# A change to a kernel

A Trainium2 kernel in raw Bass. Each change is traced through the code before it is run; then its result is given, and at the end why.

## The inputs

The reference program's inputs, by name, type and shape:

~~~text
x: float32 [2, 512, 128]
ctx_1024: float32 [2, 32, 128]
mask_BxS2_bf1: bool [2, 32]
g_xattn: float32 [1]
g_ffn: float32 [1]
L0_xattn_ln_x_g: float32 [128]
L0_xattn_ln_x_b: float32 [128]
L0_xattn_ln_l_g: float32 [128]
L0_xattn_ln_l_b: float32 [128]
L0_xattn_qn_g: float32 [64]
L0_xattn_kn_g: float32 [64]
L0_xattn_Wq: float32 [128, 1024]
L0_xattn_Wkv: float32 [128, 2048]
L0_xattn_Wout: float32 [1024, 128]
L0_xattn_bout: float32 [128]
L0_ffn_kernel_router_DE: float32 [128, 8]
L0_ffn_kernel_gating_EDF: float32 [8, 128, 256]
L0_ffn_kernel_up_EDF: float32 [8, 128, 256]
L0_ffn_kernel_down_EFD: float32 [8, 256, 128]
~~~

## The kernel

This version passes the check below. Parts that the changes do not touch are left out, as marked.

~~~python
from contextlib import ExitStack
import concourse.bass as bass
from concourse import mybir
P = 128
F32 = mybir.dt.float32
F32R = mybir.dt.float32r
F16 = mybir.dt.float16
BF16 = mybir.dt.bfloat16
U8 = mybir.dt.uint8
ALU = mybir.AluOpType
ACT = mybir.ActivationFunctionType
AX_X = mybir.AxisListType.X
# ... lines 13 to 16 left out
def flamingo_gated_block(nc, x, ctx_in, mask, g_xattn, g_ffn, ln_x_g, ln_x_b, ln_l_g, ln_l_b, qn_g, kn_g,
                         Wq, Wkv, Wout, bout, router, w_gate, w_up, w_down, out):
    B, N, D = x.shape
    C = ctx_in.shape[1]
    DH = qn_g.shape[0]
    INNER = Wq.shape[1]
    H = INNER // DH
    HG = 4
    NG = H // HG
    GC = HG * DH
    QT = N // P
    T = B * QT
# ... lines 29 to 35 left out
    E, _, F = w_gate.shape
    FC = F // P
    W3 = 3 * GC
    with ExitStack() as ctx:
        def sb(name, shape, dt):
            return ctx.enter_context(nc.sbuf_tensor(name, shape, dt))
        def ps(name, shape, dt):
            return ctx.enter_context(nc.psum_tensor(name, shape, dt))
        def sem(name):
            return ctx.enter_context(nc.semaphore(name))
        scores = [ps(f"scores{k}", [P, 1024], F32) for k in range(2)]
        turned = ps("turned", [P, 512], F32)
        attn_o = ps("attn_o", [P, 512], F32)
        proj_qk = ps("proj_qk", [P, 512], F32)
        proj_v = ps("proj_v", [P, 512], F32)
        x_sb = sb("x_sb", [P, T, D], F32)
        ctx_sb = sb("ctx_sb", [B * C, D], F32)
# ... lines 53 to 55 left out
        bout_b = sb("bout_b", [P, D], F32)
        gates = sb("gates", [P, 2], F32)
        gates_t = sb("gates_t", [P, 2], F32)
        mask_u8 = sb("mask_u8", [1, B * C], U8)
        mask_row = sb("mask_row", [1, B * C], BF16)
        ones_row = sb("ones_row", [1, P], BF16)
        ident = sb("ident", [P, P], F32)
# ... lines 63 to 73 stand in the diff
        stats = sb("stats", [P, T + 1, 6], F32)
        moments = sb("moments", [P, T + 1, 2], F32)
        ln_v = sb("ln_v", [P, 8, QT], F32)
        ln_l = sb("ln_l", [P, 8, QT], F32)
        ln_e = sb("ln_e", [P, 8, QT], F32)
        ln_t = sb("ln_t", [P, 8, 3, QT], F32)
# ... lines 80 to 89 stand in the diff
        rms_l = sb("rms_l", [P, 2, 8], F32)
        rms_e = sb("rms_e", [P, 2, 8], F32)
# ... lines 92 to 95 left out
        v_ctx = [sb(f"v_ctx{k}", [C, HG, 2, DH], F16) for k in range(B)]
        q_st = [sb(f"q_st{k}", [P, HG, N], F16) for k in range(B)]
# ... lines 98 to 107 left out
        probs_c = [sb(f"probs_c{k}", [P, HG * C], F32) for k in range(2)]
# ... lines 109 to 111 left out
        o_sb = sb("o_sb", [P, T * INNER], F32)
        oT = [q_st[k][:, :, :].rearrange("p h n -> p (h n)").bitcast(F32) for k in range(2)]
        spare = [probs[k][:, :, :].rearrange("p h n -> p (h n)") for k in range(2)]
# ... lines 115 to 129 stand in the diff
        x_in, ctx_inn, gains_in = sem("x_in"), sem("ctx_inn"), sem("gains_in")
        x_in2 = sem("x_in2")
        w0_in, w_in, rest_in, moe_in = sem("w0_in"), sem("w_in"), sem("rest_in"), sem("moe_in")
# ... lines 133 to 141 stand in the diff
                                                        ("rms_step", "norm_ok", "gain_ok", "qkhi_ok", "qklo_ok"))
        qkT_ok, qkst_ok, v_mm, vhi_ok, vlo_ok = (sem(n) for n in ("qkT_ok", "qkst_ok", "v_mm", "vhi_ok", "vlo_ok"))
        ksw_ok, vbd_ok = sem("ksw_ok"), sem("vbd_ok")
        s_ok, max_ok, exp_ok, pT_ok, raw_ok, phi_ok, plo_ok, pv_ok = (sem(n) for n in (
            "s_ok", "max_ok", "exp_ok", "pT_ok", "raw_ok", "phi_ok", "plo_ok", "pv_ok"))
# ... lines 147 to 158 stand in the diff
                if per * i + c > 0:
                    eng.wait_ge(s, per * i + c)
            else:
                eng.wait_ge(s, i * per + max(c, 1))
        FIRST = 9
        QK_SLOT = [-7, -4, -1, 2, 5]
        V_SLOT = [2, 5, 8, 11, 14]
        T_SLOT = [s + 7 for s in QK_SLOT]
# ... lines 167 to 173 stand in the diff
        def qk_bank(i, u, t):
            return (scores[1][:, 512:1024], scores[0][:, 0:512], scores[0][:, 512:1024], scores[1][:, 0:512],
                    proj_qk[:, :])[t] if is_first(i, u) else proj_qk[:, :]
        def turn_bank(i, u, t):
            return ((attn_o, turned)[t % 2] if is_first(i, u) else proj_v)[:, :].bitcast(F16)
        def is_item(i, n):
            return not isinstance(i, int) or 0 <= PER * i + n < ITEMS
        def units_at(i, n):
            for u, s in ((n // UNIT + 1, n % UNIT), (n // UNIT + 2, n % UNIT - UNIT)):
                if s >= QK_SLOT[0] and (not isinstance(i, int) or 0 <= B * i + u < UNITS):
                    yield u, s
        def tiles_at(i, n, slots, lag):
            for u, s in units_at(i, n):
                for t, at in enumerate(slots):
# ... lines 188 to 191 left out
        def run_slots(eng, slot):
            for n in range(FIRST_QK[0], FIRST):
                slot(0, n)
            with eng.Fori(0, NG - 1) as i:
                for n in range(FIRST, FIRST + PER):
                    slot(i, n)
            for n in range(FIRST, PER + 8):
                slot(NG - 1, n)
        def rows_cols(t):
            return (C, GC) if t == 0 else (P, 0)
# ... lines 202 to 209 left out
        GP = PER // HG
        CH_B0A, CH_CTX, CH_B0B, CH_B1A, CH_B1B, CH_2A, CH_2B = range(7)
# ... lines 212 to 229 stand in the diff
        OUT_SLOT = [22, 25, 28, 31]
        NORM_SLOT = OUT_SLOT[-1] + 4
        def turned_o(j):
            return proj_v[:, 0:HALF] if j < 2 * QT else scores[j % 4 // 2][:, j % 2 * 512:j % 2 * 512 + HALF]
        def oT_half(j):
            return oT[0 if j < 2 * QT else j // 2 % 2][:, j % 2 * HALF:(j % 2 + 1) * HALF]
        def y_bank(t):
            return (proj_qk if t < QT or t % 2 == 0 else proj_v)[:, 0:D]
        def out_step(i, n, lag):
            return [t for t in range(QT) if isinstance(i, int) and i == NG - 1 and n == OUT_SLOT[t] + lag]
# ... lines 240 to 246 stand in the diff
            x_v = x.rearrange("b (t p) d -> p (b t) d", p=P)
            sp.dma_start(x_sb[:, 0:QT, :], x_v[:, 0:QT, :]).then_inc(x_in, 16)
            wq_v = Wq.rearrange("d (g c) -> d g c", g=NG)
            wkv_v = Wkv.rearrange("d (k g c) -> d k g c", k=2, g=NG)
            w_v = wqkv[:, :].rearrange("p (g k c) -> p g k c", g=NG, k=3)
            for k, g in enumerate((ln_l_g, ln_l_b, ln_x_g, ln_x_b)):
                sp.dma_start(gains[:, k:k + 1], g.unsqueeze(1)).then_inc(gains_in, 16)
            sp.dma_start(w_v[:, 0, 0, :], wq_v[:, 0, :]).then_inc(w0_in, 16)
            sp.dma_start(w_v[:, 0, 1:3, :], wkv_v[:, :, 0, :]).then_inc(w0_in, 16)
            sp.dma_start(x_sb[:, QT:T, :], x_v[:, QT:T, :]).then_inc(x_in2, 16)
# ... lines 257 to 259 left out
            sp.dma_start(w_v[:, 1:NG, 0, :], wq_v[:, 1:NG, :]).then_inc(w_in, 16)
            sp.dma_start(w_v[:, 1:NG, 1, :], wkv_v[:, 0, 1:NG, :]).then_inc(w_in, 16)
            sp.dma_start(w_v[:, 1:NG, 2, :], wkv_v[:, 1, 1:NG, :]).then_inc(w_in, 16)
            sp.dma_start(bout_b[:, :], bout.partition_broadcast(P)).then_inc(rest_in, 16)
            sp.dma_start(wr[:, :], router).then_inc(rest_in, 16)
            sp.dma_start(wout[:, :, :], Wout.rearrange("(c p) d -> p c d", p=P)).then_inc(rest_in, 16)
            sp.dma_start(wg[:, :].rearrange("p (e f) -> p e f", e=E), w_gate.rearrange("e d f -> d e f")).then_inc(moe_in, 16)
            sp.dma_start(wu[:, :].rearrange("p (e f) -> p e f", e=E), w_up.rearrange("e d f -> d e f")).then_inc(moe_in, 16)
            sp.dma_start(wd[:, :].rearrange("p (e c d) -> p e c d", e=E, c=FC),
                         w_down.rearrange("e (c p) d -> p e c d", p=P)).then_inc(moe_in, 16)
            def slot(i, n):
                for u, t, tau in tiles_at(i, n, V_SLOT, 1):
                    if t == 0:
                        if isinstance(i, int):
                            need(sp, vlo_ok, i, TP, tau + 1)
                        else:
                            need(sp, o_ok, i, GP, QT * (u - 1))
                        for h in range(HG):
                            sp.dma_start(
                                v_bd[u % B][C * h:C * (h + 1), :, DH * h:DH * (h + 1)],
                                v_ctx[u % B][:, h, :, :]).then_inc(vbd_ok, 16)
                for u, t, tau in tiles_at(i, n, T_SLOT, 1):
                    if t == TILES - 1:
                        need(sp, qkst_ok, i, TP, tau + 1)
                        sp.dma_start(k_sw[u % B][0:DH, :, :], k_st[u % B][DH:P, :, :]).then_inc(ksw_ok, 16)
                        sp.dma_start(k_sw[u % B][DH:P, :, :], k_st[u % B][0:DH, :, :]).then_inc(ksw_ok, 16)
            sp.wait_ge(const_ok, 1)
            run_slots(sp, slot)
            out_v = out.rearrange("b (t p) d -> p (b t) d", p=P)
            for half in range(B):
                sp.wait_ge(y_ok, (E - 1) * B * QT + (half + 1) * QT)
                sp.dma_start(out_v[:, half * QT:(half + 1) * QT, :], x1[:, half * QT:(half + 1) * QT, :]).then_inc(out_ok, 16)
            sp.wait_ge(out_ok, 16 * B)
        @block.gpsimd
        def _(pool):
            nc.gpsimd.memset(ident[:, :], 0.0).then_inc(const_z, 1)
            nc.gpsimd.memset(ones_row[:, :], 1.0)
            for e in range(E):
                nc.gpsimd.memset(falling[:, e:e + 1], float(E - e))
# ... lines 299 to 321 stand in the diff
                        q = qk[tau % 2][:, 0:GC].rearrange("p (h d) -> p h d", d=DH)
                        nc.gpsimd.tensor_tensor(q, q, head_gain[:, :].unsqueeze(1).broadcast_to([P, HG, DH]),
                                                ALU.mult).then_inc(gain_ok, 1)
                for u, t, tau in [x for lag in (4, 5) for x in tiles_at(i, n, QK_SLOT, lag)
                                  if is_first(i, x[0]) == (lag == 4)]:
                    rows, c0 = rows_cols(t)
                    need(pool, qkhi_ok, i, TP, tau + 1)
                    hl = qk_hl[tau % 2]
                    nc.gpsimd.tensor_tensor(
                        hl[0:rows, c0 // DH:8, 1, :], qk[tau % 2][0:rows, c0:512].rearrange("p (h d) -> p h d", d=DH),
                        hl[0:rows, c0 // DH:8, 0, :], ALU.subtract).then_inc(qklo_ok, 1)
                for k, is_ctx in steps_of(i, n - 3):
                    w = P if is_ctx else 512
                    need(pool, phi_ok, i, KP, k + 1)
                    need(pool, pv_ok, i, KP, k + 1 - SPLIT)
# ... lines 337 to 352 stand in the diff
            act.dma_start(gates[:, 1:2], g_ffn.partition_broadcast(P)).then_inc(gates_in, 16)
            act.dma_start(ctx_sb[:, :], ctx_in.rearrange("b c d -> (b c) d")).then_inc(ctx_inn, 16)
            nc.scalar.preload_act_table_set("exp_and_others")
            act.wait_ge(gates_in, 32)
            nc.scalar.activation(gates_t[:, :], gates[:, :], ACT.Tanh).then_inc(gate_ok, 1)
            nc.scalar.preload_act_table_set("natural_log_exp_and_others")
            def rsqrt_start(c):
                r, n = CHAIN_ROWS[c], CHAIN_COLS[c]
                act.wait_ge(var_ok, c + 1)
# ... lines 362 to 373 stand in the diff
            def with_gain(k, bank, cols, g):
                act.wait_ge(zT_ok, k + 1)
                w = cols.stop - cols.start
                nc.scalar.activation(lnT[:, cols], bank[:, 0:w], ACT.Identity, scale=gains[:, g:g + 1],
                                     bias=gains[:, g + 1:g + 2]).then_inc(lnT_ok, 1)
            with_gain(0, turned, slice(B * N, B * N + B * C), 2)
            with_gain(1, proj_qk, slice(0, N), 0)
            rsqrt_start(CH_B1B)
            def evacuate(j):
# ... lines 383 to 386 left out
                nc.scalar.copy(oT_half(j), turned_o(j)).then_inc(oTa_ok, 1)
# ... lines 388 to 405 stand in the diff
                nc.scalar.copy(p_raw[k % RAW][:, 0:w], turned[:, 0:w]).then_inc(raw_ok, 1)
            def slot(i, n):
# ... lines 408 to 415 stand in the diff
                    g = m // HG
# ... lines 417 to 419 left out
                    nc.scalar.activation(probs[g % 2][:, m % HG, :], scores[m % 2][:, 0:KEYS], ACT.Exp,
# ... lines 421 to 453 left out
                for u, t, tau in tiles_at(i, n, T_SLOT, 1):
# ... lines 455 to 457 left out
                    if t == 0:
                        nc.scalar.copy(k_st[u % B][:, :, N:KEYS],
                                       tr[:, 512:1024].rearrange("p (h c) -> p h c", c=P)[:, :, 0:C]).then_inc(qkst_ok, 1)
                    else:
                        cols = slice((t - 1) * P, t * P)
                        nc.scalar.copy(q_st[u % B][:, :, cols], tr[:, 0:512].rearrange("p (h c) -> p h c", c=P))
                        nc.scalar.copy(k_st[u % B][:, :, cols],
# ... lines 465 to 469 left out
                        evacuate(2 * t + h)
# ... lines 471 to 478 stand in the diff
                    second_rows(0)
# ... lines 480 to 498 stand in the diff
                nc.vector.bn_stats(stats[0:rows, k, :], src).then_inc(bn_ok, 1)
            def norm_moments(k, rows, done):
                dve.wait_ge(bn_ok, done)
# ... lines 502 to 507 left out
            def rsqrt_finish(c):
# ... lines 509 to 512 left out
                link(nc.vector.tensor_tensor(a[0], e, e, ALU.mult))
                link(nc.vector.tensor_tensor(a[1], a[0], v, ALU.mult))
                link(nc.vector.tensor_scalar(a[2], a[1], -0.5, 1.5, ALU.mult, ALU.add))
                link(nc.vector.tensor_tensor(ln_r[0:r, c, 0:n], a[2], e, ALU.mult))
            def first_norm(b, c):
                tiles = range(b * QT, (b + 1) * QT)
                dve.wait_ge(x_in if b == 0 else x_in2, 16)
                done = bn[0]
# ... lines 521 to 523 left out
                for k, t in enumerate(tiles):
                    last = norm_moments(t, P, done + k + 1)
                link(last)
                nc.vector.tensor_scalar(ln_v[:, c, :], moments[:, b * QT:(b + 1) * QT, 1], LN_EPS, None,
                                        ALU.add).then_inc(var_ok, 1)
            def second_norm(b, c1, c2):
                var = moments[:, b * QT:(b + 1) * QT, 1]
                link(nc.vector.tensor_tensor(ln_t[:, c2, 0, :], ln_r[:, c1, :], ln_r[:, c1, :], ALU.mult))
                link(nc.vector.tensor_tensor(ln_t[:, c2, 1, :], ln_t[:, c2, 0, :], var, ALU.mult))
                nc.vector.tensor_scalar(ln_v[:, c2, :], ln_t[:, c2, 1, :], LN_EPS, None, ALU.add).then_inc(var_ok, 1)
            def normalise(b, c1, c2):
                link(nc.vector.tensor_tensor(ln_s[:, b * QT:(b + 1) * QT], ln_r[:, c1, :], ln_r[:, c2, :], ALU.mult))
# ... lines 536 to 547 stand in the diff
            norm_stats(T, B * C, ctx_sb[:, :])
            bn[0] += 1
            link(norm_moments(T, B * C, bn[0]))
            nc.vector.tensor_scalar(ln_v[0:B * C, CH_CTX, 0:1], moments[0:B * C, T, 1:2], LN_EPS, None,
                                    ALU.add).then_inc(var_ok, 1)
# ... lines 553 to 555 left out
            nc.vector.tensor_scalar(z[0:B * C, T, :], ctx_sb[:, :], moments[0:B * C, T, 0:1], ln_r[0:B * C, CH_CTX, 0:1],
                                    ALU.subtract, ALU.mult).then_inc(z_ok, 1)
# ... lines 558 to 565 left out
            nc.vector.scalar_tensor_tensor(out=head_gain[:, :], in0=head_gains[:, 0, :], scalar=DH ** -0.5,
# ... lines 567 to 574 stand in the diff
                dve.wait_ge(y_mm, 2 * t + 2)
                link(nc.vector.tensor_tensor(x1_t[:, t % 2, :], y_bank(t), bout_b[:, :], ALU.add))
                nc.vector.scalar_tensor_tensor(out=x1[:, t, :], in0=x1_t[:, t % 2, :], scalar=gates_t[:, 0:1],
                                               in1=x_sb[:, t, :], op0=ALU.mult, op1=ALU.add).then_inc(x1_ok, 1)
                dve.wait_ge(x1_ok, t + 1)
                norm_stats(t, P, x1[:, t, :])
                bn[0] += 1
                link(norm_moments(t, P, bn[0]))
                if t % QT == QT - 1:
                    b = t // QT
                    nc.vector.tensor_scalar(ln_v[:, CH_2A + b, :], moments[:, b * QT:(b + 1) * QT, 1], LN_EPS, None,
                                            ALU.add).then_inc(var_ok, 1)
            def second_z(b):
                for t in range(b * QT, (b + 1) * QT):
# ... lines 589 to 599 stand in the diff
                ins.then_inc(rt_step, 1)
                dve.wait_ge(rt_step, rstep[0])
            def route(b, phase):
                tok = slice(b * QT, (b + 1) * QT)
                fall = falling[:, :].unsqueeze(1).broadcast_to([P, QT, E])
                def r(k):
                    return rt[:, k, tok, :]
                def v(k):
                    return rs[:, k, tok]
                def over(k):
# ... lines 610 to 617 stand in the diff
                    dve.wait_ge(rt_exp, 2 * b + 1)
                    rlink(nc.vector.tensor_reduce(v(1), r(1), AX_X, ALU.add))
                    rlink(nc.vector.reciprocal(v(2), v(1)))
                    rlink(nc.vector.tensor_tensor(r(4), r(1), over(2), ALU.mult))
                if phase in (1, 2):
                    second = phase - 1
                    prob, a, best, pos = r(8 if second else 4), 5 + 4 * second, 6 if second else 3, 7 if second else 0
                    rlink(nc.vector.tensor_reduce(v(best), prob, AX_X, ALU.max))
                    rlink(nc.vector.tensor_tensor(r(a), prob, over(best), ALU.is_ge))
                    rlink(nc.vector.tensor_tensor(r(a + 1), r(a), fall, ALU.mult))
                    rlink(nc.vector.tensor_reduce(v(pos), r(a + 1), AX_X, ALU.max))
                    rlink(nc.vector.tensor_tensor(r(a + 2), r(a + 1), over(pos), ALU.is_equal))
                    if second:
                        nc.vector.tensor_tensor(v(4), v(6), v(3), ALU.subtract).then_inc(rt_exp_in, 1)
                    else:
                        rlink(nc.vector.scalar_tensor_tensor(out=r(8), in0=r(7), scalar=-2.0, in1=prob, op0=ALU.mult,
                                                             op1=ALU.add))
                if phase == 3:
# ... lines 636 to 642 left out
                    nc.vector.tensor_tensor(w_tok[:, tok, :], r(13), r(14), ALU.add).then_inc(w_ok, 1)
                    dve.wait_ge(w_ok, b + 1)
            def newton_step(i, n, k):
                for u, t, tau in tiles_at(i, n, QK_SLOT, 2):
# ... lines 647 to 650 left out
                    if k == 0:
                        need(dve, re_ok, i, TP, tau + 1)
                        nc.vector.tensor_tensor(a[0], e, meansq[0:rows, tau % 2, h0:8], ALU.mult).then_inc(rms_step, 1)
                    elif k == 1:
                        need(dve, rms_step, i, 3 * TP, 3 * tau + 1)
                        nc.vector.scalar_tensor_tensor(out=a[1], in0=a[0], scalar=-0.5, in1=e, op0=ALU.mult,
                                                       op1=ALU.mult).then_inc(rms_step, 1)
                    else:
                        need(dve, rms_step, i, 3 * TP, 3 * tau + 2)
# ... lines 660 to 667 stand in the diff
                    need(dve, den_ok, i, 2 * GP, 2 * g + 2)
                    if g % QT == QT - 1 and (not isinstance(i, int) or B * i + g // QT + 2 < UNITS):
# ... lines 670 to 672 left out
                    o = o_sb[:, bass.ds(i * GC + (t * INNER + (u // B) * GC), GC)].rearrange("p (h d) -> p h d", d=DH)
                    nc.vector.tensor_tensor(o, attn_o[:, 0:GC].rearrange("p (h d) -> p h d", d=DH),
                                            inv_sums[:, g % 2, :].unsqueeze(2).broadcast_to([P, HG, DH]),
                                            ALU.mult).then_inc(o_ok, 1)
                if is_item(i, n):
                    need(dve, s_ok, i, PER, n + 1)
                    need(dve, exp_ok, i, PER, n + 1 - NM)
                    nc.vector.tensor_reduce(neg_max[:, n % NM:n % NM + 1], scores[n % 2][:, 0:KEYS], AX_X, ALU.max,
# ... lines 681 to 687 left out
                if n % HG == 1 and is_item(i, n - 2):
# ... lines 689 to 691 left out
                    nc.vector.tensor_copy(probs_c[g % 2][:, :].rearrange("p (h c) -> p h c", c=C),
                                          probs[g % 2][:, :, N:KEYS]).then_inc(pack_ok, 1)
                if n % HG == 2 and is_item(i, n - 3):
                    g = (n - 3) // HG
                    need(dve, exp_ok, i, PER, n - 2)
                    nc.vector.tensor_scalar(sums_s[:, g % 2, :], sums[:, g % SUMS, :], V_SCALE, None,
                                            ALU.mult).then_inc(den_ok, 1)
                newton_step(i, n, 1)
                for u, t, tau in tiles_at(i, n, V_SLOT, 0):
# ... lines 701 to 707 left out
                    nc.vector.scalar_tensor_tensor(out=lo, in0=p, scalar=V_SCALE, in1=hi, op0=ALU.mult,
                                                   op1=ALU.subtract).then_inc(vlo_ok, 1)
# ... lines 710 to 715 left out
                for u, t, tau in tiles_at(i, n, QK_SLOT, 2):
# ... lines 717 to 719 left out
                    nc.vector.tensor_tensor(qk[tau % 2][0:rows, c0:512].rearrange("p (h d) -> p h d", d=DH),
                                            qk_bank(i, u, t)[0:rows, c0:512].rearrange("p (h d) -> p h d", d=DH),
                                            rms_r[0:rows, tau % 2, c0 // DH:8].unsqueeze(2).broadcast_to(
                                                [rows, 8 - c0 // DH, DH]), ALU.mult).then_inc(norm_ok, 1)
# ... lines 724 to 732 left out
                for u, t, tau in tiles_at(i, n, QK_SLOT, 1):
# ... lines 734 to 737 left out
                    nc.vector.tensor_reduce(sumsq[0:rows, tau % 2, h0:8],
                                            squares[tau % 2][0:rows, c0:512].rearrange("p (h d) -> p h d", d=DH),
                                            AX_X, ALU.add).then_inc(ss_ok, 1)
                    need(dve, ss_ok, i, TP, tau + 1)
                    nc.vector.tensor_scalar(meansq[0:rows, tau % 2, h0:8], sumsq[0:rows, tau % 2, h0:8], 1.0 / DH,
                                            RMS_EPS ** 2, ALU.mult, ALU.max).then_inc(ms_ok, 1)
                if last_slots(i, n, 2):
                    rsqrt_finish(CH_2A)
                    second_z(0)
# ... lines 747 to 795 stand in the diff
            pe.wait_ge(z_ok, 1)
            nc.tensor.transpose(turned[:, 0:B * C], z[0:B * C, T, :], ident[0:B * C, 0:B * C]).then_inc(zT_ok, 1)
            def turn_rows(b, bank):
                for t in range(QT):
                    pe.wait_ge(z_ok, 1 + b * QT + t + 1)
                    last = nc.tensor.transpose(bank[:, t * P:(t + 1) * P], z[:, b * QT + t, :], ident[:, :])
                last.then_inc(zT_ok, 1)
            turn_rows(0, proj_qk)
            pe.wait_ge(ident_h_ok, 2)
            pe.wait_ge(mask_ok, 1)
            def project(i, u, t, out_ap, c0, cols):
# ... lines 807 to 815 stand in the diff
                v, (_, kind, t) = (u, jobs[k - 1]) if k else (u - 1, jobs[-1])
                need(pe, (vlo_ok, qkst_ok)[kind], i, TP, TILES * v + t + 1)
            def times_values(i, k, cols, o, vh, vl, wait, start, stop):
# ... lines 819 to 821 left out
                nc.tensor.matmul(o, hi[:, cols], vh, start=start, stop=False, skip_group_check=True)
                nc.tensor.matmul(o, hi[:, cols], vl, start=False, stop=False, skip_group_check=True)
                if wait:
                    need(pe, plo_ok, i, KP, k + 1)
                return nc.tensor.matmul(o, lo[:, cols], vh, start=False, stop=stop, skip_group_check=True)
            def turn_o(j):
                t = j // 2
                if j == 0:
                    pe.wait_ge(o_ok, NG * T - QT)
# ... lines 831 to 834 left out
                elif j == 2 * QT:
                    pe.wait_ge(o_ok, NG * T)
# ... lines 837 to 843 left out
            def project_o(j):
                t, h = j // 2, j % 2
                pe.wait_ge(oTa_ok, j + 1)
                if j == 0:
                    pe.wait_ge(rest_in, 16 * 3)
                    pe.wait_ge(norm_ok, TILES * UNITS)
                elif h == 0:
# ... lines 851 to 855 left out
            def turn_rows2(b):
                pe.wait_ge(raw_ok, NG * KP)
                for t in range(QT):
                    pe.wait_ge(z2_ok, b * QT + t + 1)
# ... lines 860 to 875 stand in the diff
                    turn_rows(1, turned)
                if (n - 5) % HG == 0 and is_item(i, n - 6):
# ... lines 878 to 880 left out
                    times_values(i, KSTEPS * ((n - 5) // HG) - 1, slice(0, P), attn_o[:, 0:GC], v_bd[u % B][:, 0, :],
                                 v_bd[u % B][:, 1, :], True, False, True).then_inc(pv_ok, 1)
                if is_item(i, n):
# ... lines 884 to 890 left out
                    s = scores[n % 2]
# ... lines 892 to 897 left out
                for u, t, tau in tiles_at(i, n, V_SLOT, 0):
                    if not is_first(i, u):
                        proj_v_free(i, u, (V_SLOT[t], 0, t))
                    elif t:
                        need(pe, vlo_ok, i, TP, tau)
                    project(i, u, t, proj_v[:, 0:GC], 2 * GC, GC).then_inc(v_mm, 1)
                if (n - 2) % HG == 0 and is_item(i, n - 3):
# ... lines 905 to 907 left out
                    nc.tensor.transpose(turned[:, 0:P], probs_c[g % 2][:, :], ident[:, :]).then_inc(pT_ok, 1)
                if is_item(i, n - 2):
# ... lines 910 to 913 left out
                    for c in range(QT):
                        last = nc.tensor.transpose(turned[:, c * P:(c + 1) * P],
# ... lines 916 to 926 stand in the diff
                    project(i, u, t, qk_bank(i, u, t)[:, c0:512], c0, 2 * GC - c0).then_inc(qk_mm, 1)
                for u, t, tau in tiles_at(i, n, T_SLOT, 0):
                    if not is_first(i, u):
                        proj_v_free(i, u, (T_SLOT[t], 1, t))
                    elif t == 1:
                        pe.wait_ge(lnT_ok, 3)
                    elif t > 1:
# ... lines 934 to 945 left out
                if is_item(i, n - 5):
# ... lines 947 to 953 left out
                    for c in range(QT):
                        vh, vl = (v_hl[u % B][:, part, c, h * DH:(h + 1) * DH] for part in range(2))
                        last = times_values(i, k, slice(c * P, (c + 1) * P), attn_o[:, h * DH:(h + 1) * DH], vh, vl,
                                            c == 0, h == 0 and c == 0, False)
                    last.then_inc(pv_ok, 1)
            run_slots(pe, slot)
# ... lines 960 to 962 left out
            for t in range(QT, T):
                if t + 1 < T:
# ... lines 965 to 967 left out
                    project_o(2 * t + h)
# ... lines 969 to 1009 stand in the diff
        'L0_ffn_kernel_down_EFD']
_OUTS = [((2, 512, 128), 'float32')]
def kernel(**inputs):
# ... lines 1013 to 1022 left out
    for k, (shape, dtype) in enumerate(_OUTS):
# ... lines 1024 to 1029 left out
~~~

## The check

Each version is built for the chip and then run in the instruction-level simulator with its race detector on. The run must end, and the outputs must be finite and agree with the reference within bounds. A version can fail by a data race, a semaphore race, a deadlock, NaN or inf, wrong values, a read of memory that it has not written, or a refusal by the build. The simulator fills memory that was never written with NaN and refuses most reads of bytes that still belong to an earlier tile. The race detector takes semaphore waits and drains, with what follows from them, as order. Queue order serves between TensorE's matmuls and transposes, except in the row-tile case below; on another engine it does not order a compute instruction's write after an earlier compute instruction's read, whatever the distance. It also counts as data races, when nothing orders them, two engines on one PSUM bank and 32-partition quadrant, reads included; two matmuls from different row tiles of one tiling mode into one bank and quadrant; and two Pool instructions in which different Q7 cores both read or both write the same 16 partitions, the cores being counted from each operand's start partition. A wait on an engine's compute instruction covers its earlier compute instructions. Most reads of SBUF or PSUM bytes last written under another tensor's name are refused, padding included.

## Change 1, to the kernel above

~~~diff
--- before.py
+++ after.py
@@ -63,11 +63,8 @@
         ident_h = sb("ident_h", [P, P], F16)
         falling = sb("falling", [P, E], F32)
         wqkv = sb("wqkv", [P, NG * W3], F32)
-        wqkv_hi = sb("wqkv_hi", [P, NG * W3], F32R)
-        wqkv_lo = sb("wqkv_lo", [P, NG * W3], F32R)
         wout = sb("wout", [P, H // 2, D], F32)
         wr = sb("wr", [P, E], F32)
-        wr_hl = sb("wr_hl", [P, 2, E], F32R)
         wg = sb("wg", [P, E * F], F32)
         wu = sb("wu", [P, E * F], F32)
         wd = sb("wd", [P, E * FC * D], F32)
@@ -80,10 +77,8 @@
         ln_r = sb("ln_r", [P, 8, QT], F32)
         ln_s = sb("ln_s", [P, T], F32)
         z = sb("z", [P, T + 1, D], F32)
-        lnT = sb("lnT", [P, B * N + B * C], F32)
         LNW = B * N + (B - 1) * C + P
-        lnT_hi = sb("lnT_hi", [P, LNW], F32R)
-        lnT_lo = sb("lnT_lo", [P, LNW], F32R)
+        lnT = sb("lnT", [P, LNW], F32)
         squares = [sb(f"squares{k}", [P, 512], F32) for k in range(2)]
         sumsq = sb("sumsq", [P, 2, 8], F32)
         meansq = sb("meansq", [P, 2, 8], F32)
@@ -115,15 +110,11 @@
         x1 = v_hl[0][:, :, :, :].rearrange("p k t c -> p (k t c)").bitcast(F32).rearrange("p (t d) -> p t d", t=T)
         x1_t = k_sw[0][:, :, :].rearrange("p h n -> p (h n)").bitcast(F32)[:, 0:2 * D].rearrange(
             "p (t d) -> p t d", t=2)
-        x2T_hi = lnT_hi
-        x2T_lo = lnT_lo
         x2T = lnT
         rt = k_st[0][:, :, :].rearrange("p h n -> p (h n)").bitcast(F32)[:, 0:16 * T * E].rearrange(
             "p (s t e) -> p s t e", s=16, t=T)
         rs = sb("rs", [P, 8, T], F32)
         w_tok = sb("w_tok", [P, T, E], F32)
-        wgu_hi = [wqkv_hi[:, 2 * F * k:2 * F * (k + 1)] for k in range(2)]
-        wgu_lo = [wqkv_lo[:, 2 * F * k:2 * F * (k + 1)] for k in range(2)]
         th = [p_raw[k] for k in range(2)]
         gt = [p_raw[2 + k] for k in range(2)]
         hid = [spare[1][:, 512 * k:512 * (k + 1)] for k in range(2)]
@@ -133,9 +124,8 @@
         const_z, const_ok, ident_h_ok = sem("const_z"), sem("const_ok"), sem("ident_h_ok")
         mask_ok, mask_f = sem("mask_ok"), sem("mask_f")
         head_gain_ok = sem("head_gain_ok")
-        whi_ok, wlo_ok = sem("whi_ok"), sem("wlo_ok")
         bn_ok, var_ok, lnl_ok, lne_ok, newton = sem("bn_ok"), sem("var_ok"), sem("lnl_ok"), sem("lne_ok"), sem("newton")
-        z_ok, zT_ok, lnT_ok, lnhi_ok, lnlo_ok = sem("z_ok"), sem("zT_ok"), sem("lnT_ok"), sem("lnhi_ok"), sem("lnlo_ok")
+        z_ok, zT_ok, lnT_ok = sem("z_ok"), sem("zT_ok"), sem("lnT_ok")
         qk_mm, sq_ok, ss_ok, ms_ok, rl_ok, re_ok = (sem(n) for n in
                                                    ("qk_mm", "sq_ok", "ss_ok", "ms_ok", "rl_ok", "re_ok"))
         rms_step, norm_ok, gain_ok, qkhi_ok, qklo_ok = (sem(n) for n in
@@ -147,12 +137,11 @@
         pack_ok, den_ok, o_ok = sem("pack_ok"), sem("den_ok"), sem("o_ok")
         oT_mm, oTa_ok, y_mm, x1_ok = (sem(n) for n in ("oT_mm", "oTa_ok", "y_mm", "x1_ok"))
         gates_in = sem("gates_in")
-        gate_ok, wr_ok = sem("gate_ok"), sem("wr_ok")
-        z2_ok, z2T_ok, x2T_ok, x2hi_ok, x2lo_ok, logit_ok = (sem(n) for n in (
-            "z2_ok", "z2T_ok", "x2T_ok", "x2hi_ok", "x2lo_ok", "logit_ok"))
+        gate_ok = sem("gate_ok")
+        z2_ok, z2T_ok, x2T_ok, logit_ok = (sem(n) for n in ("z2_ok", "z2T_ok", "x2T_ok", "logit_ok"))
         rt_step, rt_exp_in, rt_exp, w_ok = sem("rt_step"), sem("rt_exp_in"), sem("rt_exp"), sem("w_ok")
-        wsp_hi, wsp_lo, g_mm, u_mm, th_ok, gt_ok, hid_ok, d_mm, y_ok = (sem(n) for n in (
-            "wsp_hi", "wsp_lo", "g_mm", "u_mm", "th_ok", "gt_ok", "hid_ok", "d_mm", "y_ok"))
+        g_mm, u_mm, th_ok, gt_ok, hid_ok, d_mm, y_ok = (sem(n) for n in (
+            "g_mm", "u_mm", "th_ok", "gt_ok", "hid_ok", "d_mm", "y_ok"))
         out_ok = sem("out_ok")
         def need(eng, s, i, per, c):
             if isinstance(i, int):
@@ -167,7 +156,6 @@
         FIRST_QK = [s - UNIT + 3 for s in range(TILES)]
         first_shift = {id(QK_SLOT): FIRST_QK, id(T_SLOT): [s + 5 for s in FIRST_QK],
                        id(V_SLOT): [s + 7 for s in FIRST_QK]}
-        WEIGHTS = [-6, -5, -4]
         BATCH1 = -8
         def is_first(i, u):
             return isinstance(i, int) and B * i + u == 0
@@ -212,18 +200,12 @@
         CHAIN_ROWS = [P, B * C, P, P, P, P, P]
         CHAIN_COLS = [QT, 1, QT, QT, QT, QT, QT]
         XPER = 2 * B * FC
-        XFIRST = 6
         XSLOTS = E * B * FC
-        def is_slot(i, n):
-            return not isinstance(i, int) or 0 <= XPER * i + n < XSLOTS
-        def run_expert_slots(eng, slot):
-            for n in range(-2, XFIRST):
-                slot(0, n)
-            with eng.Fori(0, E // 2 - 1) as i:
-                for n in range(XFIRST, XFIRST + XPER):
-                    slot(i, n)
-            for n in range(XFIRST, XPER + 4):
-                slot(E // 2 - 1, n)
+        def is_slot(n):
+            return 0 <= n < XSLOTS
+        def run_expert_slots(slot):
+            for n in range(-2, XSLOTS + 4):
+                slot(n)
         def expert_of(n):
             return n // 4, (n % 4) // FC, n % FC
         HALF = INNER // 2
@@ -240,7 +222,7 @@
         def last_slots(i, n, k):
             return isinstance(i, int) and i == NG - 1 and n == NORM_SLOT + k
         def logits(b):
-            return (turned, proj_v)[b][:, 0:QT * 2 * E]
+            return (turned, proj_v)[b][:, 0:QT * E]
         block = ctx.enter_context(nc.Block())
         @block.sync
         def _(sp):
@@ -299,23 +281,14 @@
             pool.wait_ge(const_z, 1)
             nc.gpsimd.affine_select(out=ident[:, :], in_=ident[:, :], compare_op=ALU.not_equal, fill=1.0, base=0,
                                     pattern=[[-1, P]], channel_multiplier=1).then_inc(ident_h_ok, 1)
-            for part in (lnT_hi, lnT_lo):
-                nc.gpsimd.memset(part[:, B * (N + C):LNW].bitcast(F32), 0.0)
+            nc.gpsimd.memset(lnT[:, B * (N + C):LNW], 0.0)
             for k in range(2):
                 nc.gpsimd.memset(qk_hl[k][:, :, :, :], 0.0)
             for k in range(B):
                 last = nc.gpsimd.memset(v_bd[k][:, :, :], 0.0)
             last.then_inc(const_ok, 1)
-            def weights_lo(g):
-                pool.wait_ge(whi_ok, g + 1)
-                cols = slice(g * W3, (g + 1) * W3)
-                nc.gpsimd.tensor_tensor(wqkv_lo[:, cols], wqkv[:, cols], wqkv_hi[:, cols].bitcast(F32),
-                                        ALU.subtract).then_inc(wlo_ok, 1)
-            weights_lo(0)
             pool.wait_ge(head_gain_ok, 1)
             def slot(i, n):
-                if isinstance(i, int) and i == 0 and n - 5 in WEIGHTS:
-                    weights_lo(1 + WEIGHTS.index(n - 5))
                 for u, t, tau in tiles_at(i, n, QK_SLOT, 3):
                     if t:
                         need(pool, norm_ok, i, TP, tau + 1)
@@ -337,16 +310,6 @@
                     nc.gpsimd.tensor_tensor(p_lo[k % SPLIT][:, 0:w], p_raw[k % RAW][:, 0:w], p_hi[k % SPLIT][:, 0:w],
                                             ALU.subtract).then_inc(plo_ok, 1)
             run_slots(pool, slot)
-            def expert_slot(i, n):
-                e, half, c = expert_of(n + 2)
-                if (n + 2) % 4 == 0 and is_slot(i, n + 2):
-                    need(pool, wsp_hi, i, 4, 2 * e + 2)
-                    need(pool, u_mm, i, XPER, 4 * (e - 1))
-                    for k, w in enumerate((wg, wu)):
-                        nc.gpsimd.tensor_tensor(wgu_lo[e % 2][:, k * F:(k + 1) * F], w[:, bass.ds(i * (2 * F) + e * F, F)],
-                                                wgu_hi[e % 2][:, k * F:(k + 1) * F].bitcast(F32),
-                                                ALU.subtract).then_inc(wsp_lo, 1)
-            run_expert_slots(pool, expert_slot)
         @block.scalar
         def _(act):
             act.dma_start(gates[:, 0:1], g_xattn.partition_broadcast(P)).then_inc(gates_in, 16)
@@ -362,12 +325,8 @@
                 nc.scalar.activation(ln_l[0:r, c, 0:n], ln_v[0:r, c, 0:n], ACT.Ln).then_inc(lnl_ok, 1)
                 act.wait_ge(lnl_ok, c + 1)
                 nc.scalar.activation(ln_e[0:r, c, 0:n], ln_l[0:r, c, 0:n], ACT.Exp, scale=-0.5).then_inc(lne_ok, 1)
-            def weights_hi(g):
-                act.wait_ge(w0_in if g == 0 else w_in, 32 if g == 0 else 48)
-                nc.scalar.copy(wqkv_hi[:, g * W3:(g + 1) * W3], wqkv[:, g * W3:(g + 1) * W3]).then_inc(whi_ok, 1)
             rsqrt_start(CH_B0A)
             rsqrt_start(CH_CTX)
-            weights_hi(0)
             rsqrt_start(CH_B0B)
             rsqrt_start(CH_B1A)
             act.wait_ge(gains_in, 16 * 7)
@@ -388,18 +347,11 @@
             def second_rows(b):
                 act.wait_ge(z2T_ok, b + 1)
                 nc.scalar.copy(x2T[:, b * N:(b + 1) * N], (turned, attn_o)[b][:, :]).then_inc(x2T_ok, 1)
-                act.wait_ge(x2T_ok, b + 1)
-                nc.scalar.copy(x2T_hi[:, b * N:(b + 1) * N], x2T[:, b * N:(b + 1) * N]).then_inc(x2hi_ok, 1)
             def route_exp(b, k):
                 tok = slice(b * QT, (b + 1) * QT)
                 act.wait_ge(rt_exp_in, 2 * b + k + 1)
                 o, a = (rs[:, 5, tok], rs[:, 4, tok]) if k else (rt[:, 1, tok, :], rt[:, 0, tok, :])
                 nc.scalar.activation(o, a, ACT.Exp).then_inc(rt_exp, 1)
-            def expert_weights_hi(i, e):
-                need(act, u_mm, i, XPER, 4 * (e - 1))
-                for k, w in enumerate((wg, wu)):
-                    nc.scalar.copy(wgu_hi[e % 2][:, k * F:(k + 1) * F],
-                                   w[:, bass.ds(i * (2 * F) + e * F, F)]).then_inc(wsp_hi, 1)
             def raw(i, k, w):
                 need(act, pT_ok, i, KP, k + 1)
                 need(act, plo_ok, i, KP, k + 1 - RAW)
@@ -408,8 +360,6 @@
                 if isinstance(i, int) and i == 0:
                     if n == BATCH1:
                         with_gain(2, turned, slice(N, B * N), 0)
-                    if n in WEIGHTS:
-                        weights_hi(1 + WEIGHTS.index(n))
                 rms = list(tiles_at(i, n, QK_SLOT, 2))
                 m = n - 1
                 if is_item(i, m):
@@ -471,8 +421,6 @@
                 if last_slots(i, n, 0):
                     rsqrt_start(CH_2A)
             run_slots(act, slot)
-            act.wait_ge(moe_in, 48)
-            expert_weights_hi(0, 0)
             for j in range(2 * QT, 2 * T):
                 evacuate(j)
                 if j == 2 * QT + 1:
@@ -480,19 +428,16 @@
                 if j == 2 * QT + 5:
                     route_exp(0, 0)
             rsqrt_start(CH_2B)
-            def expert_slot(i, n):
-                e, half, c = expert_of(n + 2)
-                if (n + 2) % 4 == 0 and is_slot(i, n + 2) and n != -2:
-                    expert_weights_hi(i, e)
-                if is_slot(i, n):
-                    need(act, g_mm, i, XPER, n + 1)
-                    need(act, gt_ok, i, XPER, n - 1)
+            def expert_slot(n):
+                if is_slot(n):
+                    need(act, g_mm, 0, 0, n + 1)
+                    need(act, gt_ok, 0, 0, n - 1)
                     nc.scalar.activation(th[n % 2][:, :], scores[n % 2][:, 0:512], ACT.Tanh, scale=0.5).then_inc(th_ok, 1)
-                if isinstance(i, int) and i == 0 and n == 0:
+                if n == 0:
                     second_rows(1)
-                if isinstance(i, int) and i == 0 and n in (1, 3, 5):
+                if n in (1, 3, 5):
                     route_exp((n - 1) // 2 if n < 5 else 1, (1, 0, 1)[n // 2])
-            run_expert_slots(act, expert_slot)
+            run_expert_slots(expert_slot)
         @block.vector
         def _(dve):
             def norm_stats(k, rows, src):
@@ -536,12 +481,6 @@
                 for t in range(b * QT, (b + 1) * QT):
                     nc.vector.tensor_scalar(z[:, t, :], x_sb[:, t, :], moments[:, t, 0:1], ln_s[:, t:t + 1],
                                             ALU.subtract, ALU.mult).then_inc(z_ok, 1)
-            def split_ln(k, cols):
-                dve.wait_ge(lnT_ok, k + 1)
-                nc.vector.tensor_copy(lnT_hi[:, cols], lnT[:, cols]).then_inc(lnhi_ok, 1)
-                dve.wait_ge(lnhi_ok, k + 1)
-                nc.vector.tensor_tensor(lnT_lo[:, cols], lnT[:, cols], lnT_hi[:, cols].bitcast(F32),
-                                        ALU.subtract).then_inc(lnlo_ok, 1)
             bn = [0]
             first_norm(0, CH_B0A)
             dve.wait_ge(ctx_inn, 16)
@@ -567,8 +506,6 @@
                                            in1=head_gains[:, 1, :], op0=ALU.mult, op1=ALU.mult).then_inc(head_gain_ok, 1)
             nc.vector.tensor_scalar(mask_row[:, :], mask_u8[:, :], 1.0, MASKED, ALU.subtract, ALU.mult).then_inc(mask_ok, 1)
             dve.wait_ge(const_ok, 1)
-            split_ln(0, slice(B * N, B * N + B * C))
-            split_ln(1, slice(0, N))
             rsqrt_finish(CH_B1B)
             normalise(1, CH_B1A, CH_B1B)
             def residual(t):
@@ -589,11 +526,6 @@
                     nc.vector.tensor_scalar(z[:, t, :], x1[:, t, :], moments[:, t, 0:1],
                                             ln_r[:, CH_2A + b, t % QT:t % QT + 1], ALU.subtract,
                                             ALU.mult).then_inc(z2_ok, 1)
-            def second_lo(b):
-                cols = slice(b * N, (b + 1) * N)
-                dve.wait_ge(x2hi_ok, b + 1)
-                nc.vector.tensor_tensor(x2T_lo[:, cols], x2T[:, cols], x2T_hi[:, cols].bitcast(F32),
-                                        ALU.subtract).then_inc(x2lo_ok, 1)
             rstep = [0]
             def rlink(ins):
                 rstep[0] += 1
@@ -610,8 +542,7 @@
                     return v(k).unsqueeze(2).broadcast_to([P, QT, E])
                 if phase == 0:
                     dve.wait_ge(logit_ok, QT * (b + 1))
-                    rlink(nc.vector.tensor_reduce(r(3), logits(b).rearrange("p (t k e) -> p t e k", t=QT, k=2), AX_X,
-                                                  ALU.add))
+                    rlink(nc.vector.tensor_copy(r(3), logits(b).rearrange("p (t e) -> p t e", t=QT)))
                     rlink(nc.vector.tensor_reduce(v(0), r(3), AX_X, ALU.max))
                     nc.vector.tensor_tensor(r(0), r(3), over(0), ALU.subtract).then_inc(rt_exp_in, 1)
                 if phase == 1:
@@ -660,8 +591,6 @@
                         nc.vector.scalar_tensor_tensor(out=rms_r[0:rows, tau % 2, h0:8], in0=a[1], scalar=1.5, in1=e,
                                                        op0=ALU.add, op1=ALU.mult).then_inc(rms_step, 1)
             def slot(i, n):
-                if isinstance(i, int) and n == BATCH1:
-                    split_ln(2, slice(N, B * N))
                 if n % HG == 1 and is_item(i, n - 9):
                     g = (n - 9) // HG
                     need(dve, pv_ok, i, KP, KSTEPS * (g + 1))
@@ -747,49 +676,42 @@
                 for t in out_step(i, n, 0):
                     if t == 0:
                         dve.wait_ge(rest_in, 16 * 3)
-                        nc.vector.tensor_copy(wr_hl[:, 0, :], wr[:, :]).then_inc(wr_ok, 1)
-                        dve.wait_ge(wr_ok, 1)
-                        nc.vector.tensor_tensor(wr_hl[:, 1, :], wr[:, :], wr_hl[:, 0, :].bitcast(F32),
-                                                ALU.subtract).then_inc(wr_ok, 1)
                         dve.wait_ge(gate_ok, 1)
                 for t in out_step(i, n, 3):
                     residual(t)
             run_slots(dve, slot)
-            second_lo(0)
             for t in range(QT, T):
                 residual(t)
                 if t < QT + 2:
                     route(0, t - QT)
             rsqrt_finish(CH_2B)
             second_z(1)
-            def expert_slot(i, n):
-                if is_slot(i, n):
-                    need(dve, th_ok, i, XPER, n + 1)
-                    need(dve, hid_ok, i, XPER, n - 1)
+            def expert_slot(n):
+                if is_slot(n):
+                    need(dve, th_ok, 0, 0, n + 1)
+                    need(dve, hid_ok, 0, 0, n - 1)
                     nc.vector.scalar_tensor_tensor(out=gt[n % 2][:, :], in0=th[n % 2][:, :], scalar=1.0,
                                                    in1=scores[n % 2][:, 0:512], op0=ALU.add,
                                                    op1=ALU.mult).then_inc(gt_ok, 1)
-                    need(dve, gt_ok, i, XPER, n + 1)
-                    need(dve, u_mm, i, XPER, n + 1)
-                    need(dve, d_mm, i, XPER, n - 1)
+                    need(dve, gt_ok, 0, 0, n + 1)
+                    need(dve, u_mm, 0, 0, n + 1)
+                    need(dve, d_mm, 0, 0, n - 1)
                     nc.vector.tensor_tensor(hid[n % 2][:, :], gt[n % 2][:, :], scores[n % 2][:, 512:1024],
                                             ALU.mult).then_inc(hid_ok, 1)
-                if isinstance(i, int) and i == 0 and 0 <= n <= 5:
-                    if n == 0:
-                        second_lo(1)
+                if 0 <= n <= 5:
                     route((0, 0, 1, 1, 1, 1)[n], (2, 3, 0, 1, 2, 3)[n])
                 m = n - 2
-                if is_slot(i, m) and m % FC == FC - 1:
+                if is_slot(m) and m % FC == FC - 1:
                     e, half, _ = expert_of(m)
-                    need(dve, d_mm, i, XPER, m + 1)
+                    need(dve, d_mm, 0, 0, m + 1)
                     for k in range(QT):
                         t = half * QT + k
-                        need(dve, y_ok, i, 2 * T, T * (e - 1) + t + 1)
+                        need(dve, y_ok, 0, 0, T * (e - 1) + t + 1)
                         nc.vector.scalar_tensor_tensor(
                             out=x1[:, t, :], in0=(turned, attn_o)[half][:, k * D:(k + 1) * D],
-                            scalar=w_tok[:, t, bass.ds(i * 2 + e, 1)], in1=x1[:, t, :], op0=ALU.mult,
+                            scalar=w_tok[:, t, e:e + 1], in1=x1[:, t, :], op0=ALU.mult,
                             op1=ALU.add).then_inc(y_ok, 1)
-            run_expert_slots(dve, expert_slot)
+            run_expert_slots(expert_slot)
         @block.tensor
         def _(pe):
             pe.wait_ge(ident_h_ok, 1)
@@ -807,9 +729,7 @@
                 first = B * N + (u % B) * C if t == 0 else (u % B) * N + (t - 1) * P
                 toks = slice(first, first + P)
                 w = bass.ds(i * W3 + ((u // B) * W3 + c0), cols)
-                nc.tensor.matmul(out_ap, lnT_hi[:, toks], wqkv_hi[:, w], start=True, stop=False)
-                nc.tensor.matmul(out_ap, lnT_hi[:, toks], wqkv_lo[:, w], start=False, stop=False)
-                return nc.tensor.matmul(out_ap, lnT_lo[:, toks], wqkv_hi[:, w], start=False, stop=True)
+                return nc.tensor.matmul(out_ap, lnT[:, toks], wqkv[:, w], start=True, stop=True)
             def proj_v_free(i, u, s):
                 jobs = sorted([(a, 0, t) for t, a in enumerate(V_SLOT)] + [(a, 1, t) for t, a in enumerate(T_SLOT)])
                 k = jobs.index(s)
@@ -860,16 +780,14 @@
                     last = nc.tensor.transpose((turned, attn_o)[b][:, t * P:(t + 1) * P], z[:, b * QT + t, :], ident[:, :])
                 last.then_inc(z2T_ok, 1)
             def router_logits(b):
-                pe.wait_ge(x2lo_ok, b + 1)
-                pe.wait_ge(wr_ok, 2)
+                pe.wait_ge(x2T_ok, b + 1)
+                pe.wait_ge(rest_in, 16 * 3)
                 if b:
                     pe.wait_ge(x1_ok, T)
-                r = wr_hl[:, :, :].rearrange("p k e -> p (k e)")
                 for t in range(QT):
-                    o = logits(b)[:, t * 2 * E:(t + 1) * 2 * E]
+                    o = logits(b)[:, t * E:(t + 1) * E]
                     toks = slice((b * QT + t) * P, (b * QT + t + 1) * P)
-                    nc.tensor.matmul(o, x2T_hi[:, toks], r, start=True, stop=False)
-                    nc.tensor.matmul(o, x2T_lo[:, toks], r, start=False, stop=True).then_inc(logit_ok, 1)
+                    nc.tensor.matmul(o, x2T[:, toks], wr[:, :], start=True, stop=True).then_inc(logit_ok, 1)
             def slot(i, n):
                 if isinstance(i, int) and n == BATCH1:
                     pe.wait_ge(lnT_ok, 1)
@@ -916,11 +834,13 @@
                                                    probs[(m // HG) % 2][:, m % HG, c * P:(c + 1) * P], ident[:, :])
                     last.then_inc(pT_ok, 1)
                 for u, t, tau in tiles_at(i, n, QK_SLOT, 0):
-                    need(pe, wlo_ok, i, 1, u // B + 1)
                     if isinstance(i, int) and i == 0 and u < B:
-                        pe.wait_ge(lnlo_ok, (2 if u == 0 else 3) if t else 1)
+                        pe.wait_ge(w0_in, 32)
+                        pe.wait_ge(lnT_ok, (2 if u == 0 else 3) if t else 1)
                         if u == 0 and t == TILES - 1:
                             pe.wait_ge(lnT_ok, 2)
+                    elif not isinstance(i, int) or u // B:
+                        pe.wait_ge(w_in, 48)
                     if not is_first(i, u):
                         need(pe, norm_ok, i, TP, tau)
                     _, c0 = rows_cols(t)
@@ -969,41 +889,36 @@
                 if t == QT:
                     router_logits(0)
             pe.wait_ge(moe_in, 48)
-            def expert_slot(i, n):
-                if isinstance(i, int) and i == 0 and n == 2:
+            def expert_slot(n):
+                if n == 2:
                     router_logits(1)
-                if is_slot(i, n):
+                if is_slot(n):
                     e, half, c = expert_of(n)
                     toks = slice(half * N, (half + 1) * N)
-                    if n % 4 == 0:
-                        need(pe, wsp_lo, i, 4, 2 * e + 2)
-                    if isinstance(i, int) and i == 0 and n < 4:
-                        pe.wait_ge(x2lo_ok, half + 1)
-                    need(pe, hid_ok, i, XPER, n - 1)
-                    for k, done in enumerate((g_mm, u_mm)):
-                        o = scores[n % 2][:, k * 512:(k + 1) * 512]
-                        w = slice(k * F + c * P, k * F + (c + 1) * P)
-                        nc.tensor.matmul(o, wgu_hi[e % 2][:, w], x2T_hi[:, toks], start=True, stop=False)
-                        nc.tensor.matmul(o, wgu_hi[e % 2][:, w], x2T_lo[:, toks], start=False, stop=False)
-                        nc.tensor.matmul(o, wgu_lo[e % 2][:, w], x2T_hi[:, toks], start=False,
+                    if n < 4:
+                        pe.wait_ge(x2T_ok, half + 1)
+                    need(pe, hid_ok, 0, 0, n - 1)
+                    for k, (w, done) in enumerate(((wg, g_mm), (wu, u_mm))):
+                        nc.tensor.matmul(scores[n % 2][:, k * 512:(k + 1) * 512],
+                                         w[:, e * F + c * P:e * F + (c + 1) * P], x2T[:, toks], start=True,
                                          stop=True).then_inc(done, 1)
-                if isinstance(i, int) and i == 0 and n == 1:
+                if n == 1:
                     turn_rows2(1)
                 m = n - 1
-                if is_slot(i, m):
+                if is_slot(m):
                     e, half, c = expert_of(m)
-                    need(pe, hid_ok, i, XPER, m + 1)
+                    need(pe, hid_ok, 0, 0, m + 1)
                     if c == 0:
-                        need(pe, y_ok, i, 2 * T, T * (e - 1) + (half + 1) * QT)
-                        if isinstance(i, int) and i == 0 and m < 4:
+                        need(pe, y_ok, 0, 0, T * (e - 1) + (half + 1) * QT)
+                        if m < 4:
                             pe.wait_ge(rt_step, 1)
                     for k in range(QT):
                         last = nc.tensor.matmul((turned, attn_o)[half][:, k * D:(k + 1) * D],
                                                 hid[m % 2][:, k * P:(k + 1) * P],
-                                                wd[:, bass.ds(i * (2 * FC * D) + (e * FC + c) * D, D)],
+                                                wd[:, (e * FC + c) * D:(e * FC + c + 1) * D],
                                                 start=(c == 0 and k == 0), stop=(c == FC - 1), skip_group_check=True)
                     last.then_inc(d_mm, 1)
-            run_expert_slots(pe, expert_slot)
+            run_expert_slots(expert_slot)
 _INS = ['x', 'ctx_1024', 'mask_BxS2_bf1', 'g_xattn', 'g_ffn', 'L0_xattn_ln_x_g', 'L0_xattn_ln_x_b', 'L0_xattn_ln_l_g',
         'L0_xattn_ln_l_b', 'L0_xattn_qn_g', 'L0_xattn_kn_g', 'L0_xattn_Wq', 'L0_xattn_Wkv', 'L0_xattn_Wout',
         'L0_xattn_bout', 'L0_ffn_kernel_router_DE', 'L0_ffn_kernel_gating_EDF', 'L0_ffn_kernel_up_EDF',
~~~

### Trace

1. Hunks in order.
   - Buffers: `wqkv_hi`, `wqkv_lo`, `wr_hl`, `lnT_hi` and `lnT_lo` go. `lnT` widens to `LNW`, and `x2T` stays an alias of it. `wgu_hi` and `wgu_lo` go.
   - Semaphores: `whi_ok`, `wlo_ok`, `lnhi_ok`, `lnlo_ok`, `wr_ok`, `x2hi_ok`, `x2lo_ok`, `wsp_hi` and `wsp_lo` go.
   - Helpers: `WEIGHTS` and `XFIRST` go; expert slots become a static loop; `logits` narrows to `QT * E`.
   - Pool: the memset now targets `lnT[:, B*(N+C):LNW]`; `weights_lo` and its expert slot go.
   - ACT: `weights_hi`, the `x2T_hi` copy and `expert_weights_hi` go.
   - DVE: `split_ln`, `second_lo` and the router split go; `route` phase 0 copies the logits; expert indices are static.
   - PE: three fp32r matmuls become one fp32 matmul, and waits become `w0_in`, `w_in`, `lnT_ok`, `x2T_ok` and `rest_in`.

2. Sizes. `out` is (2, 512, 128), so B=2, N=512, D=128, QT=4, T=8. `probs_c` is `[P, HG * C]` and is transposed into `turned[:, 0:P]`, so HG*C=128 and C=32. Then LNW = 1024+32+128 = 1184. The memset covers columns 1088 to 1183. ACT's `with_gain` covers 1024:1088, 0:512 and 512:1024. Every column of `lnT` therefore has a writer under its own name, and the padding's only writer before its first read is Pool.

3. Operands. `nc.tensor.matmul(out_ap, lnT[:, toks], wqkv[:, w], start=True, stop=True)` has a 128-column fp32 stationary operand and at most 512 fp32 moving columns, so its output stays in one bank. The Trainium skill says one matmul output fits in one 2 KiB bank of 512 fp32 values, and 2*GC is 512 since GC = 4*64. The expert matmuls write `scores[n % 2][:, k * 512:(k + 1) * 512]`, also one bank each. Space shrinks, since five large buffers leave against 96 columns added.

4. Does the first context projection wait for everything it reads? For u=0, t=0, `first = B * N + 0 = 1024` and `toks` is 1024:1152. That takes 64 columns from `with_gain(0)` and 64 columns, 1088:1152, from Pool's memset. The waits are now `pe.wait_ge(w0_in, 32)` and `pe.wait_ge(lnT_ok, 1)`. The first is SP's two weight loads, the second is ACT's `with_gain(0)`. Neither is a Pool instruction after the memset, so the padding has to be ordered by some other route.

5. The old route: DVE did `dve.wait_ge(const_ok, 1)`, then `split_ln(0, ...)`, whose subtraction incremented `lnlo_ok`. PE waited on `lnlo_ok`. Pool increments `const_ok` on the last `v_bd` memset, which covers its earlier memsets. That chain ordered the padding before PE, and the change removes both the split and the wait.

6. What else does PE wait on before that projection? In printed order: `ident_h_ok` 1, `z_ok` 1, `z_ok` 2 to 5 in `turn_rows(0, proj_qk)`, `ident_h_ok` 2 and `mask_ok` 1.
   - `ident_h_ok` 1 comes from `affine_select`, which Pool issues before the padding memset. It covers earlier Pool work, not later.
   - `mask_ok` is incremented by the DVE line directly before `dve.wait_ge(const_ok, 1)`, so it does not carry `const_ok`.
   - `z_ok` 1 to 5 are the context and batch 0 normalisations, on DVE, also before that wait.
   - The second `ident_h_ok` increment is in a left-out line. The printed Pool and ACT setups contain no such copy, which leaves the DVE setup ahead of the printed `const_ok` wait.

7. Could ACT carry it? `with_gain(0)` waits on `zT_ok` 1 from PE; before it ACT waits on `gates_in`, `var_ok` up to `CH_B1A`, `lnl_ok` and `gains_in`. Those `var_ok` increments come from DVE norm steps, and DVE's printed steps there follow no Pool work. SP's `sp.wait_ge(const_ok, 1)` stands after the loads, so `w0_in` carries nothing either.

8. Does the slot order save it through batch 1? With UNIT=16 (QT*HG) and TILES=5, `FIRST_QK` is -13 to -9, while `BATCH1` is -8. DVE's `normalise(1, ...)` comes after the `const_ok` wait and would order PE through `turn_rows(1, turned)`, but that stands at n=-8. The projection of t=0 is at n=-13, five slots earlier. At n=-13 no item is active and `is_first` skips the `norm_ok` wait, so nothing intervenes. The write of `lnT[:, 1088:1152]` by Pool and the read by PE have no order.

9. How would it show in time? The memset is small and early, while PE has first to wait out a layer norm and its table loads, so the data would likely be zero already and no NaN arises. The stationary padding columns only feed output rows 32 to 127, which `rows_cols(0)` discards for the context. Values would stay right; the ordering is what is missing.

10. Remaining weights. For u//B ≥ 1 or a register-valued i, PE waits `w_in` 48, which is all three loads on that semaphore. Each V projection follows the same unit's QK tile of the same `t` on PE. These close.

11. Second phase. `second_rows` writes `lnT` columns after `z2T_ok`, a PE transpose issued after the projections, so their reads are complete. `router_logits(0)` waits `x2T_ok` 1 and `rest_in` 48, then overwrites `turned`, whose ACT read is what `x2T_ok` marks. `route` phase 0 reads 4*E columns laid out as `(t e)`, matching `logits(b)[:, t * E:(t + 1) * E]`.

12. Experts. At n=0 `need(pe, hid_ok, 0, 0, -1)` emits nothing; `scores[0]` was last read by ACT's `evacuate`, and the last `project_o` waits for `oTa_ok`. At n=2 `hid_ok` 1 frees `scores[0]`. At e=0, `T * (e - 1) + t + 1` is at most 0, so no wait is emitted; at e=1 it runs from 1 to 8. At m=0 `rt_step` 1 protects `turned` from being overwritten before the logits copy. The last n, XSLOTS+3, is past `is_slot`. No fault here.

13. Weighing. The only finding is the padding of `lnT`: removing `split_ln` also removed PE's only visible order after Pool's `const_ok`. It holds on every schedule, since no wait chain covers it, and it is met at the first projection. The residual doubt is the left-out setup line that makes `ident_h`. The forecast is a data race on SBUF between Pool's memset and PE's read.

Verdict before the run: it fails with a data race (chance of passing: 8 in 100).

### Result

The version failed with a data race.

~~~text
RaceCondition: Single-core race (core 0)
READ(lnT) without proper synchronization with prior op WRITE(lnT) which is Pool instruction #17, but this READ is only synchronized with Pool instructions through #16.
Prior Instruction I-145 :  PL Memset out=[dt.float32@lnT_set+1088:[[1184, 128], [1, 96]]] mode=Const constant=0 
Current Instruction I-3761 :  PE Matmult wait:S[lnT_ok]>=1 out=[dt.float32@scores1_set+768:[[1024, 128], [1, 256]]] in=[dt.float32@wqkv_set+256:[[3072, 128], [1, 256]], dt.float32@lnT_set+1024:[[1184, 128], [1, 128]]] start_tensor_calc=True stop_tensor_calc=True tile_size=(128, 128) tile_position=(0, 0)  update:S[qk_mm]++1
~~~

## Trying a fix

Step 4 found this fault: the Pool memset at `lnT_set+1088`, Pool #17, is unordered before PE's read from `lnT_set+1024`. As step 6 says, `ident_h_ok` covers only earlier Pool work, hence #16. PE must wait on `const_ok` before its first projection.

~~~diff
--- before.py
+++ after.py
@@ -726,4 +726,5 @@
             pe.wait_ge(ident_h_ok, 2)
             pe.wait_ge(mask_ok, 1)
+            pe.wait_ge(const_ok, 1)
             def project(i, u, t, out_ap, c0, cols):
                 first = B * N + (u % B) * C if t == 0 else (u % B) * N + (t - 1) * P
~~~

`const_ok` is incremented once, on Pool's last `v_bd` memset, and so covers the earlier memset of `lnT`. The wait precedes every projection, including u=1 with its padding up to column 1184. Pool reaches that increment without needing PE, so no wait cycle appears, and no count or space changes. The printed `x2T_ok`, `hid_ok` and `y_ok` chains close the later phases; a second ordering fault in left-out lines is the remaining risk. Chance of passing: 88 in 100.

The patched version passed the check.

The run confirms that `pe.wait_ge(const_ok, 1)` removes the reported race and that no second fault shows in the check; the patched version was not run on a chip. The wait cures the fault and keeps every part of the change. It also holds PE's projections behind the `qk_hl` and `v_bd` memsets, which they do not read; a semaphore on the `lnT` memset would be narrower.

## Why change 1 failed

The deciding rule is the check's: only semaphore waits and drains, with what follows from them, order two engines. Before the change two routes protected the padding: `lnlo_ok`, and `need(pe, wlo_ok, i, 1, u // B + 1)`, whose count Pool's `weights_lo(0)` supplied after the memsets. Either alone kept the order.

A chip lacks the order too; the Trainium skill's overview says engines synchronise only through semaphores. But the racing columns feed only output rows 64 to 127 of this matmul, while the printed readers take `[0:rows]` with `rows` = C = 32. Wrong results are therefore unlikely on a chip (not run; the squaring lines are left out).

The trace in hindsight. Steps 4 to 8 decided it: the read of the padding, the lost `lnlo_ok` path, and the absence of another route in the changed kernel. The passing run of the patched version bears that out.

One count is false. Step 3 says "five large buffers leave"; four do (`wqkv_hi`, `wqkv_lo`, `lnT_hi`, `lnT_lo`), and `wr_hl` is a small `[P, 2, E]`. The conclusion on space stands.

Step 13 is also false where it calls the `split_ln` route "PE's only visible order after Pool's `const_ok`", and step 5 misses the same point: the deleted `wlo_ok` wait was a second route past the memsets. The verdict is unaffected, since the change removes both.

Step 6 placed the second `ident_h_ok` increment from left-out lines. The message settles that doubt, since PE's known order with Pool ends before the memset. Step 8 took UNIT and TILES partly from left-out lines. Step 9's timing is a guess that no run on a chip shows. No second fault was named, and none appeared.

To carry over. When a change removes an intermediate copy together with its semaphore, list every writer of the bytes the consumer now reads directly, padding memsets on other engines included, and find for each a chain of waits or drains that reaches the consumer's first read of those bytes.
